# A change to a kernel

A Trainium2 kernel in raw Bass. Each change is traced through the code before it is run; then its result is given, and at the end why.

## The inputs

From the reference program:

~~~python
kernel_name = 'mk_perceiver_d1_seqx_r4_3489e7'
~~~

The reference program's inputs, by name, type and shape:

~~~text
x: float32 [32, 32, 512]
ctx_512: float32 [32, 257, 128]
L0_xattn_Wq: float32 [2048, 512]
L0_xattn_w_kc_q: float32 [16, 128, 384]
L0_xattn_w_kc_kv: float32 [16, 128, 128]
L0_xattn_W_qr: float32 [16, 384, 64]
L0_xattn_W_kr: float32 [16, 128, 64]
L0_xattn_Wo: float32 [512, 2048]
L0_attn_ln_w: float32 [512]
L0_attn_ln_b: float32 [512]
L0_attn_W_in: float32 [512, 2576]
L0_attn_dt_bias: float32 [16]
L0_attn_A_log: float32 [16]
L0_attn_D: float32 [16]
L0_attn_norm_w: float32 [1024]
L0_attn_W_out: float32 [1024, 512]
L0_attn_fc1_w: float32 [512, 2048]
L0_attn_fc1_b: float32 [2048]
L0_attn_fc2_w: float32 [2048, 512]
L0_attn_fc2_b: float32 [512]
L0_ffn_gate_weight: float32 [8, 512]
L0_ffn_gate_w: float32 [8, 352, 512]
L0_ffn_up_w: float32 [8, 352, 512]
L0_ffn_down_w: float32 [8, 512, 352]
L0_ffn_sh_gate_w: float32 [704, 512]
L0_ffn_sh_up_w: float32 [704, 512]
L0_ffn_sh_down_w: float32 [512, 704]
~~~

## The kernel

This version passes the check below. Parts that the changes do not touch are left out, as marked.

~~~python
from contextlib import ExitStack
import concourse.bass as bass
from concourse import mybir
F32 = mybir.dt.float32
F32R = mybir.dt.float32r
U32 = mybir.dt.uint32
ALU = mybir.AluOpType
ACT = mybir.ActivationFunctionType
AX_X = mybir.AxisListType.X
P = 128
B, S, D = 32, 32, 512
L = 257
TOK = B * S
TT = TOK // P
DC = D // P
# ... lines 16 to 22 left out
def wait(e, sem, value):
    if isinstance(value, int) and value <= 0:
        return
    e.wait_ge(sem, value)
# ... lines 27 to 33 left out
    def sb(self, name, shape, dt=F32):
        return self.ctx.enter_context(self.nc.sbuf_tensor(f"{self.tag}_{name}", shape, dt))
# ... lines 36 to 46 left out
def phase_context_tail(nc, d, g):
    with ExitStack() as ctx:
# ... lines 49 to 51 left out
        loaded, rotated, split, turned_T = (n.sem(x) for x in ("loaded", "rotated", "split", "turned_T"))
# ... lines 53 to 55 left out
        def _(sp):
# ... lines 57 to 62 left out
            sp.wait_ge(split, 2)
            for r, part in enumerate((hi, lo, hi)):
                sp.dma_start(d["tail_rows"][:, r, :], part[:].bitcast(F32)).then_inc(g["tail_stored"], 16)
        @block.vector
        def _(v):
# ... lines 68 to 74 left out
            v.tensor_copy(hi[:], turned[:]).then_inc(split, 1)
            v.wait_ge(split, 1)
            v.tensor_tensor(lo[:], turned[:], hi[:].bitcast(F32), ALU.subtract).then_inc(split, 1)
            v.wait_ge(turned_T, 1)
            for c in range(2):
                v.tensor_copy(g["tailT_hi"][:, :, c], ps[:, 0, 0:B]).then_inc(split, 1)
            v.wait_ge(split, 4)
            for c in range(2):
                v.tensor_tensor(g["tailT_lo"][:, :, c], ps[:, 0, 0:B], g["tailT_hi"][:, :, 0].bitcast(F32),
                                ALU.subtract).then_inc(split, 1)
# ... lines 85 to 88 left out
class Norm:
# ... lines 90 to 168 left out
    def high_parts(self, act):
        if self.affine:
            act.wait_ge(self.wb_in, 16)
        for t in range(TT):
            act.wait_ge(self.transposed, t + 1)
            src = self.bank(t)
            if self.affine:
                for c in range(DC):
                    act.activation(self.affine[1][:, t, c, :], src[:, c, :], ACT.Identity, scale=self.wb[:, 0, c:c + 1],
# ... lines 178 to 180 left out
            act.activation(self.g["xT_hi"][:, :, t * P:(t + 1) * P], src, ACT.Copy).then_inc(self.hi_done, 1)
def phase_heads(nc, d, g, q, G_hi, G_lo):
    psum, xT_hi, xT_lo = g["psum"], g["xT_hi"], g["xT_lo"]
    M1, M2, CB, GB, QB = 0, 1, 2, 3, 4
    with ExitStack() as ctx:
        n = Names(nc, ctx, "heads")
        norm = Norm(n, g, q, loaded=g["x_loaded"])
        wq = n.sb("wq", [P, 2, D])
# ... lines 189 to 192 left out
        woT = n.sb("woT", [P, 2, D])
# ... lines 194 to 269 left out
        def _(act):
            def step(h, p):
                act.wait_ge(m1_ready, h + 1)
                wait(act, m2_ready, h)
                act.activation(m1[:], psum[0:R, M1, 0:P], ACT.Copy).then_inc(m1_kept, 1)
                act.wait_ge(c_ready, h + 1)
                wait(act, q_ready, 2 * (h - 1))
                act.activation(C_hi[:, p, :, :], psum[:, CB, :].rearrange("p (c k) -> p c k", c=DC),
                               ACT.Copy).then_inc(c_hi_kept, 1)
# ... lines 279 to 285 left out
        def _(v):
# ... lines 287 to 302 left out
            def split_cg(h, p):
# ... lines 304 to 307 left out
                gcols = bass.ds(h * D, D)
# ... lines 309 to 323 left out
def phase_attention(nc, d, g, q, G_hi, G_lo):
# ... lines 325 to 327 left out
    NJ = HS // P
    KVB = 4
    with ExitStack() as ctx:
# ... lines 331 to 342 left out
        total, scale = n.sb("total", [P, 2, NJ]), n.sb("scale", [P, 2, NJ])
# ... lines 344 to 346 left out
        S_ = n.sem
        tables, raw_in, rot, rot_mid, tail_in = S_("tables"), S_("raw_in"), S_("rot"), S_("rot_mid"), [S_(f"tail_in{i}") for i in range(KVB)]
        rot_a, tail_cols = S_("rot_a"), S_("tail_cols")
        kvT_ready, kvT_hi_ok, kvT_ok, kv_hi_ok, kv_ok = (S_(x) for x in ("kvT_ready", "kvT_hi_ok", "kvT_ok", "kv_hi_ok", "kv_ok"))
        q_hi_ok, q_ok = S_("q_hi_ok"), S_("q_ok")
        sc_ready, low_ok, exp_ok, inv_ok, pr_ok, p_split, p_tail = (S_(x) for x in (
            "sc_ready", "low_ok", "exp_ok", "inv_ok", "pr_ok", "p_split", "p_tail"))
        pt_ready, pt_hi_ok, pt_ok, ptail_ok = (S_(x) for x in ("pt_ready", "pt_hi_ok", "pt_ok", "ptail_ok"))
        c_ready, c_hi_ok, c_ok, o_ready, o_ok = (S_(x) for x in ("c_ready", "c_hi_ok", "c_ok", "o_ready", "o_ok"))
        stats_ok = S_("stats_ok")
# ... lines 357 to 430 left out
        def _(pe):
# ... lines 432 to 469 left out
            def output(t):
                pe.wait_ge(c_ok, BPT * (t + 1))
                pe.wait_ge(pt_ok, 2 * (BPT * (t + 1) + 1) if not isinstance(t, int) else min(2 * (BPT * (t + 1) + 1), 2 * B))
                for h in range(H):
                    m = passes(pe, psum[:, PT0, :], cT_hi[:, h, :], cT_lo[:, h, :], G_hi[:, h * D:(h + 1) * D],
                               G_lo[:, h * D:(h + 1) * D], h == 0, h == H - 1)
# ... lines 476 to 496 left out
        def _(act):
            def prepare(b, u):
# ... lines 499 to 501 left out
                act.activation(kvT_hi[:, p, 0:2 * P], psum[:, KT, 0:2 * P], ACT.Copy).then_inc(kvT_hi_ok, 1)
            def queries_hi(b, u):
                wait(act, sc_ready, NJ * (b - 1))
                act.activation(q_hi[:, u % 2, :], q[:, b, :], ACT.Copy).then_inc(q_hi_ok, 1)
            def context_rows_hi(b, u):
                act.wait_ge(rot, b + 1)
                wait(act, c_ready, b - KVB + 1)
                act.activation(kv_hi[:, u, :, :], kvr[:, u % 2, :, :], ACT.Copy).then_inc(kv_hi_ok, 1)
# ... lines 510 to 517 left out
            def probs_hi(b, u):
                act.wait_ge(pt_ready, b + 1)
                wait(act, c_ready, b)
                act.activation(pT_tail[:], psum[0:3, KT, :], ACT.Copy).then_inc(ptail_ok, 1)
                for c in range(2):
                    act.activation(pT_hi[:, c, :], psum[:, PT0 + c, :], ACT.Copy).then_inc(pt_hi_ok, 1)
            def context_hi(b, u):
# ... lines 525 to 527 left out
                act.activation(cT_hi[:, :, u * S:(u + 1) * S], psum[:, CT, :].rearrange("p (h s) -> p h s", s=S),
                               ACT.Copy).then_inc(c_hi_ok, 1)
# ... lines 530 to 549 left out
        def _(v):
# ... lines 551 to 560 left out
            def normalise(b, u):
                p = u % 2
                for j in range(NJ):
                    if j % 2 == 0:
                        pair = slice(j, j + 2)
                        v.wait_ge(exp_ok, NJ * b + j + 2)
                        v.reciprocal(scale[:, p, pair], total[:, p, pair]).then_inc(inv_ok, 1)
                        v.wait_ge(inv_ok, 2 * b + j // 2 + 1)
                    v.tensor_scalar(pr[:, p, j, 0:L], pr[:, p, j, 0:L], scale[:, p, j:j + 1], None,
# ... lines 570 to 611 left out
DI, HD, NST, NH, NX = 1024, 64, 64, 16, 4
REP = NH // NX
ZC = DI // P
FEATS = 2 * ZC + 4
Z0, C0, X0, B0 = 0, ZC, 2 * ZC, 2 * ZC + 2
LOW = 32
TINY = 2.0 ** -126
def project_programs(nc, n, d, g, mlp, feat, bias, cumS):
# ... lines 620 to 700 left out
    def split_hi(act, k, p):
        act.wait_ge(loaded[p], 16 * (k // 2 + 1) if isinstance(k, int) else 8 * (k - p) + 16)
        wait(act, f_ready, 2 * (k - 1))
        act.activation(w_hi[:, :, slot[p]], raw[:, :, slot[p]], ACT.Copy).then_inc(w_hi_ok, 1)
# ... lines 705 to 708 left out
    def scalar(act):
# ... lines 710 to 714 left out
        def keep(k, p):
            for half in range(NHALF):
                act.wait_ge(f_ready, 2 * k + half + 1)
                act.activation(feat[:, bass.ds(k, 1), half * HALF:(half + 1) * HALF],
                               psum[:, 2 * p + half:2 * p + half + 1, :], ACT.Copy).then_inc(f_kept, 1)
        for k in range(ZC):
            keep_z(k, k % 2)
            split_hi(act, k + 2, k % 2)
            if k == 0:
                act.wait_ge(dtT_ready, 1)
                act.activation(dtT, psum[0:NH, DTT:DTT + NHALF, :], ACT.Copy).then_inc(dtT_ok, 1)
            if k == 1:
# ... lines 727 to 729 left out
                act.activation(u[:], mag[:], ACT.Exp, scale=-1.0).then_inc(a_chain, 1)
# ... lines 731 to 734 left out
        with act.Fori(ZC // 2, FEATS // 2 - 1) as i:
# ... lines 736 to 740 left out
    def split(v, k, p):
        v.wait_ge(w_hi_ok, k + 1)
        v.tensor_tensor(w_lo[:, :, slot[p]], raw[:, :, slot[p]], w_hi[:, :, slot[p]].bitcast(F32),
                        ALU.subtract).then_inc(w_ok, 1)
    def vector_first(v):
        split(v, 0, 0)
        split(v, 1, 1)
# ... lines 748 to 751 left out
    def vector(v):
# ... lines 753 to 787 left out
            v.tensor_copy(cumT_hi, both).then_inc(cumT_hi_ok, 1)
            v.wait_ge(cumT_hi_ok, 1)
            v.tensor_copy(cumS[0:NH, :], cumT_hi[0:NH, :].bitcast(F32)).then_inc(cumS_ok, 1)
            v.tensor_tensor(cumS[LOW:LOW + NH, :], both[LOW:LOW + NH, :], cumT_hi[LOW:LOW + NH, :].bitcast(F32),
                            ALU.subtract).then_inc(cumS_ok, 1)
        for k in range(2, EARLY):
            split(v, k, k % 2)
            if k == 3:
                dt_path()
            if k == 5:
                keep_cum()
            if k == 7:
                split_cumT()
        with v.Fori(EARLY // 2, FEATS // 2) as i:
            split(v, 2 * i, 0)
            split(v, 2 * i + 1, 1)
    made = Parts()
    made.sync_first, made.scalar_first, made.vector_first = sync_first, scalar_first, vector_first
    made.sync, made.gpsimd, made.tensor, made.scalar, made.vector = sync, gpsimd, tensor, scalar, vector
    return made
DT_STEPS = 14
def phase_scan(nc, d, g, feat, bias, cumS):
    psum, ident, x = g["psum"], g["ident"], g["x"]
# ... lines 811 to 817 stand in the diff
        masks, ident_r = n.sb("masks", [P, REP, P], F32R), n.sb("ident_r", [P, P], F32R)
        pick = n.sb("pick", [P, NH], F32R)
        ones = n.sb("ones", [P, 2])
        power, ms, rs = n.sb("power", [P, 1]), n.sb("ms", [P, 2]), n.sb("rs", [P, 2])
        zeros = n.sb("zeros", [P, D])
        C_hi, C_lo = n.sb("C_hi", [P, 2, ZC, P], F32R), n.sb("C_lo", [P, 2, ZC, P], F32R)
        B_hi, B_lo = n.sb("B_hi", [P, 2, 2, P], F32R), n.sb("B_lo", [P, 2, 2, P], F32R)
        xs, tbias = n.sb("xs", [P, 2, P]), n.sb("tbias", [P, 2, NH])
        xt_hi, xt_lo = n.sb("xt_hi", [P, 2, 2 * P], F32R), n.sb("xt_lo", [P, 2, 2 * P], F32R)
        E = n.sb("E", [P, 2, REP, P])
        W_hi, W_lo = n.sb("W_hi", [P, 2, REP, P], F32R), n.sb("W_lo", [P, 2, REP, P], F32R)
        skip = n.sb("skip", [P, 2, REP, P])
        y = n.sb("y", [P, 2, REP, P])
# ... lines 831 to 837 stand in the diff
            "cb_hi_ok", "cb_ok", "xs_ok", "tbias_ok", "xt_ready", "xt_hi_ok", "xt_ok"))
        cu_ready, s_ready, e_ok, w_ok, whi_ok, wlo_ok, skip_ok = (S_(k) for k in (
            "cu_ready", "s_ready", "e_ok", "w_ok", "whi_ok", "wlo_ok", "skip_ok"))
        y_ready, yd_ok, yg_ok, sq_ok, yhi_ok, ylo_ok = (S_(k) for k in ("y_ready", "yd_ok", "yg_ok", "sq_ok", "yhi_ok", "ylo_ok"))
        ss_ready, ms_ok, rs_ok, o_ready, o_ok = (S_(k) for k in ("ss_ready", "ms_ok", "rs_ok", "o_ready", "o_ok"))
        block = ctx.enter_context(nc.Block())
        def run(e, slot):
            for t in range(3):
                for k in range(NX):
                    slot(t, t % 2, k)
            with e.Fori(1, TT // 2 - 1) as i:
                for k in range(NX):
                    slot(2 * i + 1, 1, k)
                for k in range(NX):
                    slot(2 * i + 2, 0, k)
            for k in range(NX):
                slot(TT - 1, 1, k)
        def ahead(f, t, p, k, steps):
            c, k = divmod(k + steps, NX)
            if not (isinstance(t, int) and t + c >= TT):
                f(t + c, (p + c) % 2, k)
        def another(t):
# ... lines 860 to 872 stand in the diff
                sp.dma_start(rows, zeros[:].rearrange("p (o k) -> p o k", o=1).to_broadcast([P, SLOTS // P, D])).then_inc(zeroed, 16)
            sp.wait_ge(zeroed, 16 * NT)
        @block.gpsimd
        def _(pool):
            pool.memset(power[:], -0.5).then_inc(set_up, 1)
            pool.memset(ones[:], 1.0).then_inc(set_up, 1)
            pool.memset(zeros[:], 0.0).then_inc(zero_set, 1)
            def copy_x(t):
                wait(pool, xt_ready, t)
                wait(pool, skip_ok, 2 * t)
                pool.tensor_copy(xs[:], feat[:, X0:X0 + 2, bass.ds(t * P, P)]).then_inc(xs_ok, 1)
            def split_cb(t, p):
                pool.wait_ge(cb_hi_ok, 2 * t + 1)
                pool.tensor_tensor(C_lo[:, p, :, :], feat[:, C0:C0 + ZC, bass.ds(t * P, P)], C_hi[:, p, :, :].bitcast(F32),
                                   ALU.subtract).then_inc(cb_ok, 1)
                pool.wait_ge(cb_hi_ok, 2 * t + 2)
                pool.tensor_tensor(B_lo[:, p, :, :], feat[:, B0:B0 + 2, bass.ds(t * P, P)], B_hi[:, p, :, :].bitcast(F32),
                                   ALU.subtract).then_inc(cb_ok, 1)
            def skip_path(t, m):
                wait(pool, yg_ok, 2 * t + m - 1)
                pool.wait_ge(xs_ok, t + 1)
                pool.tensor_tensor(skip[:, m, :, :], xs[:, m, :].rearrange("p (o t) -> p o t", o=1).to_broadcast([P, REP, P]),
                                   feat[:, REP * m:REP * (m + 1), bass.ds(t * P, P)], ALU.mult).then_inc(skip_ok, 1)
# ... lines 896 to 906 left out
            def slot(t, p, k):
                if k == 0 and earlier(t):
                    fold_squares(t - 1, 1)
                if k == 0 and another(t):
                    split_cb(t + 1, 1 - p)
                if k == 1:
                    skip_path(t, 1)
                    if another(t):
                        copy_x(t + 1)
                if k == 2 and earlier(t):
                    root(t - 1, 1 - p)
                if k == 3:
                    fold_squares(t, 0)
                if k == 3 and another(t):
                    skip_path(t + 1, 0)
            copy_x(0)
            split_cb(0, 0)
            skip_path(0, 0)
            pool.wait_ge(set_up, 2)
            run(pool, slot)
            fold_squares(TT - 1, 1)
            root(TT - 1, 1)
# ... lines 929 to 936 stand in the diff
                act.activation(B_hi[:, p, :, :], feat[:, B0:B0 + 2, bass.ds(t * P, P)], ACT.Copy).then_inc(cb_hi_ok, 1)
            def x_hi(t, p):
                act.wait_ge(xt_ready, t + 1)
                wait(act, y_ready, NX * (t - 1))
                act.activation(xt_hi[:, p, :], psum[:, MB, 0:2 * P], ACT.Copy).then_inc(xt_hi_ok, 1)
            def exponentials(t, p, k):
                act.wait_ge(cu_ready, NX * t + k + 1)
                act.wait_ge(tbias_ok, t + 1)
                wait(act, wlo_ok, NX * t + k - 1)
                for j in range(REP):
                    h = k * REP + j
                    i = act.activation(E[:, k % 2, j, :], psum[:, CU + k % 2, j * P:(j + 1) * P], ACT.Exp,
                                       bias=tbias[:, p, h:h + 1])
                i.then_inc(e_ok, 1)
            def weights_hi(t, p, k):
                act.wait_ge(w_ok, NX * t + k + 1)
                wait(act, y_ready, NX * t + k - 1)
                act.activation(W_hi[:, k % 2, :, :], E[:, k % 2, :, :], ACT.Copy).then_inc(whi_ok, 1)
            def gated(t, m):
                act.wait_ge(yg_ok, 2 * t + m + 1)
                wait(act, o_ready, 2 * t + m - 1)
                act.activation(y_hi[:, REP * m:REP * (m + 1), :], y[:, m, :, :], ACT.Copy).then_inc(yhi_ok, 1)
                wait(act, fold_ok, 2 * t + m - 1)
                act.activation(sq[:, REP * m:REP * (m + 1), :], y[:, m, :, :], ACT.Square).then_inc(sq_ok, 1)
            def slot(t, p, k):
                ahead(exponentials, t, p, k, 2)
                ahead(weights_hi, t, p, k, 1)
# ... lines 964 to 976 stand in the diff
                    if another(t):
                        x_hi(t + 1, 1 - p)
            cb_hi(0, 0)
            x_hi(0, 0)
            exponentials(0, 0, 0)
            weights_hi(0, 0, 0)
            exponentials(0, 0, 1)
            act.wait_ge(consts, 48)
            run(act, slot)
            gated(TT - 1, 1)
        @block.vector
        def _(v):
            v.wait_ge(consts, 48)
            v.tensor_tensor(pick[:], ident[:, 0:NH], ident[:, LOW:LOW + NH], ALU.add).then_inc(consts_r, 1)
            v.tensor_copy(ident_r[:], ident[:]).then_inc(consts_r, 1)
            for j in range(REP):
# ... lines 993 to 999 stand in the diff
                v.tensor_copy(tbias[:, p:p + 1, :], bias[:, bass.ds(t, 1), :]).then_inc(tbias_ok, 1)
            def x_lo(t, p):
                v.wait_ge(xt_hi_ok, t + 1)
                v.tensor_tensor(xt_lo[:, p, :], psum[:, MB, 0:2 * P], xt_hi[:, p, :].bitcast(F32), ALU.subtract).then_inc(xt_ok, 1)
            def weigh(t, p, k):
                v.wait_ge(e_ok, NX * t + k + 1)
                v.wait_ge(s_ready, NX * t + k + 1)
                v.tensor_tensor(E[:, k % 2, :, :], psum[:, SB + k % 2, :].rearrange("p (j t) -> p j t", j=REP),
                                E[:, k % 2, :, :], ALU.mult).then_inc(w_ok, 1)
            def weights_lo(t, p, k):
                v.wait_ge(whi_ok, NX * t + k + 1)
                v.tensor_tensor(W_lo[:, k % 2, :, :], E[:, k % 2, :, :], W_hi[:, k % 2, :, :].bitcast(F32),
                                ALU.subtract).then_inc(wlo_ok, 1)
            def gate(t, m):
                v.wait_ge(y_ready, NX * t + 2 * m + 2)
                wait(v, sq_ok, 2 * t + m - 1)
                wait(v, ylo_ok, 2 * t + m - 1)
                for r in range(2):
                    rows = slice(64 * r, 64 * (r + 1))
                    i = v.tensor_tensor(y[rows, m, :, :], psum[rows, YB + r, :].rearrange("p (j t) -> p j t", j=REP),
                                        feat[rows, REP * m:REP * (m + 1), bass.ds(t * P, P)], ALU.mult)
                i.then_inc(yd_ok, 1)
# ... lines 1022 to 1028 left out
            def gated_lo(t, m):
                v.wait_ge(yhi_ok, 2 * t + m + 1)
                v.tensor_tensor(y_lo[:, REP * m:REP * (m + 1), :], y[:, m, :, :],
                                y_hi[:, REP * m:REP * (m + 1), :].bitcast(F32), ALU.subtract).then_inc(ylo_ok, 1)
            def mean_square(t, p):
                v.wait_ge(ss_ready, t + 1)
                v.tensor_scalar(ms[:, p:p + 1], psum[:, MB, 256:257], 1.0 / DI, EPS, ALU.mult, ALU.add).then_inc(ms_ok, 1)
            def add_to_x(t, p):
                v.wait_ge(o_ready, 2 * (t + 1))
                v.wait_ge(rs_ok, t + 1)
                v.scalar_tensor_tensor(out=x[:, bass.ds(t, 1), :], in0=psum[:, OB:OB + 1, :], scalar=rs[:, p:p + 1],
                                       in1=x[:, bass.ds(t, 1), :], op0=ALU.mult, op1=ALU.add).then_inc(o_ok, 1)
            def statistics(t):
                v.wait_ge(o_ok, t + 1)
                v.bn_stats(g["stats"][:, bass.ds(t, 1), :], x[:, bass.ds(t, 1), :]).then_inc(stats_ok, 1)
            def slot(t, p, k):
                ahead(weigh, t, p, k, 1)
                if k == 0 and another(t):
                    tile_bias(t + 1, 1 - p)
                if k == 0 and earlier(t):
                    gate(t - 1, 1)
                if k == 2:
                    gate(t, 0)
# ... lines 1052 to 1059 stand in the diff
                if k == 1 and earlier(t):
                    mean_square(t - 1, 1 - p)
                if k == 2:
                    gated_lo(t, 0)
                if k == 3 and another(t):
                    x_lo(t + 1, 1 - p)
                if k == 3 and earlier(t):
                    statistics(t - 1)
            tile_bias(0, 0)
            x_lo(0, 0)
            weigh(0, 0, 0)
            weights_lo(0, 0, 0)
            run(v, slot)
            gate(TT - 1, 1)
            gated_lo(TT - 1, 1)
            mean_square(TT - 1, 1)
            add_to_x(TT - 1, 1)
            statistics(TT - 1)
        @block.tensor
        def _(pe):
            def transpose_x(t):
                pe.wait_ge(xs_ok, t + 1)
                wait(pe, ms_ok, t - 1)
# ... lines 1083 to 1108 left out
            def project(t, m):
# ... lines 1110 to 1112 left out
                for c in range(REP * m, REP * (m + 1)):
                    i = passes(pe, psum[:, OB, :], y_hi[:, c, :], y_lo[:, c, :], wo_hi[:, c, :], wo_lo[:, c, :],
                               c == 0, c == ZC - 1)
# ... lines 1116 to 1122 left out
            def slot(t, p, k):
# ... lines 1124 to 1128 left out
                if k == 1 and earlier(t):
                    squares(t - 1)
                    project(t - 1, 1)
                if k == 3:
                    if not earlier(t):
                        pe.wait_ge(wo_ok, ZC)
                    project(t, 0)
            pe.wait_ge(set_up, 2)
# ... lines 1137 to 1147 left out
def phase_ffn(nc, d, g, tag, groups, widths, gated, w1_names, w2_name, tok_w=None, bias=None,
              make_norm=None, make_route=None, make_after=None):
    psum, x, xT_hi, xT_lo = g["psum"], g["x"], g["xT_hi"], g["xT_lo"]
    NC, F, NW = len(widths), sum(widths), len(w1_names)
    UP, DN = 0, 4
    with ExitStack() as ctx:
        n = Names(nc, ctx, tag)
        raw1 = n.sb("raw1", [P, NW, DC, F])
        raw2 = n.sb("raw2", [P, NC, D])
        w1_hi, w1_lo = n.sb("w1_hi", [P, 2, NW, DC, F], F32R), n.sb("w1_lo", [P, 2, NW, DC, F], F32R)
        w2_hi, w2_lo = n.sb("w2_hi", [P, 2, NC, D], F32R), n.sb("w2_lo", [P, 2, NC, D], F32R)
# ... lines 1159 to 1164 left out
        S_ = n.sem
        bias_in, in1, in2 = S_("bias_in"), S_("in1"), S_("in2")
        w_hi_ok, w_ok, side_ok = S_("w_hi_ok"), S_("w_ok"), S_("side_ok")
        up_ready, act_ok, hh_ok, hhi_ok, h_ok = S_("up_ready"), S_("act_ok"), S_("hh_ok"), S_("hhi_ok"), S_("h_ok")
        dn_ready, dn_ok = S_("dn_ready"), S_("dn_ok")
        NWS = NW + 1
        U = NC * NHALF
        UB = 4 // NW
        norm = make_norm(n)
        route = make_route(n) if make_route else None
        after = None
# ... lines 1176 to 1221 left out
        def _(act):
            def split(k, p):
                act.wait_ge(in1, 16 * NW * (k + 1))
                wait(act, dn_ready, TT * (k - 1))
                for i in range(NW):
                    act.activation(w1_hi[:, p, i, :, :], raw1[:, i, :, :], ACT.Copy).then_inc(w_hi_ok, 1)
                act.wait_ge(in2, 16 * NC * (k + 1))
                full = sum(1 for wd in widths if wd == P)
                last = act.activation(w2_hi[:, p, 0:full, :], raw2[:, 0:full, :], ACT.Copy)
                if full < NC:
                    last = act.activation(w2_hi[0:widths[-1], p, full, :], raw2[0:widths[-1], full, :], ACT.Copy)
                last.then_inc(w_hi_ok, 1)
            def half_step(k, p, half):
                for c, wd in enumerate(widths):
# ... lines 1236 to 1250 left out
                    act.activation(h_hi[0:wd, c, half * HALF:(half + 1) * HALF], hh[0:wd, m % 2, :],
                                   ACT.Copy).then_inc(hhi_ok, 1)
                    if route and is_first(k) and m == 0:
                        route.scalar(act)
            def group(k, p):
                half_step(k, p, 0)
                if not is_last(k):
                    split(k + 1, 1 - p)
                elif after:
                    after.scalar_first(act)
                half_step(k, p, 1)
            if norm.affine:
                split(0, 0)
                norm.high_parts(act)
            else:
                norm.high_parts(act)
                split(0, 0)
# ... lines 1268 to 1273 left out
        def _(v):
            def split(k, p):
                if tok_w is not None:
                    wait(v, dn_ok, TT * (k - 1))
                    if not is_first(k):
                        v.wait_ge(route.done, 1 if isinstance(k, int) and k < NSH else 2)
                    v.tensor_copy(side[:, p, :], tok_w[:, :, bass.ds(k, 1)]).then_inc(side_ok, 1)
                else:
                    if isinstance(k, int) and k == 0:
                        v.wait_ge(bias_in, 16)
                    wait(v, act_ok, U * (k - 1))
                    v.tensor_copy(side[:, p, 0:NC], b_all[:, bass.ds(k, 1), :]).then_inc(side_ok, 1)
                for i in range(NW):
                    v.wait_ge(w_hi_ok, NWS * k + i + 1)
                    v.tensor_tensor(w1_lo[:, p, i, :, :], raw1[:, i, :, :], w1_hi[:, p, i, :, :].bitcast(F32),
                                    ALU.subtract).then_inc(w_ok, 1)
                v.wait_ge(w_hi_ok, NWS * (k + 1))
                full = sum(1 for wd in widths if wd == P)
                last = v.tensor_tensor(w2_lo[:, p, 0:full, :], raw2[:, 0:full, :], w2_hi[:, p, 0:full, :].bitcast(F32),
                                       ALU.subtract)
                if full < NC:
                    wd = widths[-1]
                    last = v.tensor_tensor(w2_lo[0:wd, p, full, :], raw2[0:wd, full, :], w2_hi[0:wd, p, full, :].bitcast(F32),
                                           ALU.subtract)
                last.then_inc(w_ok, 1)
            def half_step(k, p, half):
                for c, wd in enumerate(widths):
# ... lines 1301 to 1309 left out
                    if route and is_first(k):
                        route.section(v, m)
# ... lines 1312 to 1321 left out
            def group(k, p):
                half_step(k, p, 0)
                if not is_last(k):
                    split(k + 1, 1 - p)
                elif after:
# ... lines 1327 to 1335 left out
            split(0, 0)
# ... lines 1337 to 1340 left out
        def _(pe):
            def group(k, p):
                pe.wait_ge(w_ok, NWS * (k + 1))
                for half in range(NHALF):
# ... lines 1345 to 1348 left out
                    for c, wd in enumerate(widths):
                        m = half * NC + c
                        wait(pe, hh_ok if gated else act_ok, U * k + m - UB + 1)
                        for i in range(NW):
# ... lines 1353 to 1378 left out
NE, NG, FE, NSH, TOP = 8, 4, 352, 2, 2
NEX = NE + NSH
WD = [P, P, FE - 2 * P]
NC = len(WD)
SLOTS = 256
NT = (TOP * TOK + NE * (SLOTS - 1)) // SLOTS
EXT = TOK // SLOTS
def route_programs(n, d, g):
# ... lines 1387 to 1390 left out
    before = n.sb("before", [P, NE, NE])
    steps_of = n.sb("steps_of", [P, NE, EXT])
    tile_no = n.sb("tile_no", [P, NT, NE])
    earlier = n.sb("earlier", [P, 2, P])
# ... lines 1395 to 1401 left out
    slot_f, slot, weight = n.sb("slot_f", [P, TOP, TT]), n.sb("slot", [P, TOP, TT], U32), n.sb("weight", [P, TOP, TT])
# ... lines 1403 to 1405 left out
    loaded, split, ready, chain, exp_ok = (n.sem(k) for k in ("gate_loaded", "gate_split", "logits", "chain", "exp_ok"))
    chosen_ok, pos_ready, pos_kept, expert_ok, slot_ok, weight_ok = (n.sem(k) for k in (
        "chosen_ok", "pos_ready", "pos_kept", "expert_ok", "slot_ok", "weight_ok"))
    def sync(sp):
        for dst, src in ((gw, "gate_weight"), (before, "before"), (steps_of, "steps_of"), (tile_no, "tile_no"), (earlier, "earlier")):
            sp.dma_start(dst[:], d[src]).then_inc(loaded, 16)
    def tensor_first(pe):
        pe.wait_ge(split, 2)
# ... lines 1414 to 1418 left out
        m.then_inc(lgT_ready, 1)
    def tensor(pe, m):
        if m == 0:
            pe.wait_ge(lgT_ok, 1)
            for t in range(TT):
                i = pe.transpose(psum[:, LB, t * NE:(t + 1) * NE], lgT[:, t // 4, (t % 4) * P:(t % 4 + 1) * P], g["ident"][0:NE, 0:NE])
            i.then_inc(ready, 1)
        if m == 2:
            pe.wait_ge(chosen_ok, 1)
            for r in range(2):
                i = pe.matmul(psum[:, LB, r * TT * NE:(r + 1) * TT * NE], earlier[:, r, :], chosen[:].rearrange("p t e -> p (t e)"),
                              start=True, stop=True)
            i.then_inc(pos_ready, 1)
    def scalar_first(act):
        act.wait_ge(lgT_ready, 1)
        act.activation(lgT, psum[0:NE, LTB:LTB + NHALF, :], ACT.Copy).then_inc(lgT_ok, 1)
    def scalar(act):
        act.wait_ge(chain, 2)
        act.activation(lg[:], lg[:], ACT.Exp).then_inc(exp_ok, 1)
    def vector_first(v):
        v.wait_ge(loaded, 80)
        v.tensor_copy(gw_hi[:], gw[:]).then_inc(split, 1)
        v.wait_ge(split, 1)
# ... lines 1442 to 1452 stand in the diff
            instruction.then_inc(chain, 1)
            v.wait_ge(chain, steps[0])
        def per_tile(a, m):
            return a.rearrange("p (t o) -> p t o", o=1).to_broadcast([P, TT, m])
        def compare(s, m):
            other = s[:].rearrange("p t (o f) -> p t o f", o=1).to_broadcast([P, TT, m, m])
            own = s[:].rearrange("p t (e o) -> p t e o", o=1).to_broadcast([P, TT, m, m])
            low = before[:, 0:m, 0:m].rearrange("p (o e) f -> p o e f", o=1).to_broadcast([P, TT, m, m])
            link(v.tensor_tensor(gt[:, :, 0:m, 0:m], other, own, ALU.is_gt))
            link(v.tensor_tensor(eq[:, :, 0:m, 0:m], other, own, ALU.is_equal))
            link(v.tensor_tensor(eq[:, :, 0:m, 0:m], eq[:, :, 0:m, 0:m], low, ALU.mult))
        def fewer_than_two(out, m):
            a, b = gt[:, :, 0:m, 0:m], eq[:, :, 0:m, 0:m]
            link(v.tensor_tensor(a, a, b, ALU.add))
            link(v.tensor_reduce(out[:], a, AX_X, ALU.add))
            return v.tensor_scalar(out[:], out[:], float(TOP), None, ALU.is_lt)
        grouped = "p t (g e) -> p t g e"
        if m == 0:
            v.wait_ge(ready, 1)
            logits = psum[:, LB, 0:TT * NE].rearrange("p (t e) -> p t e", e=NE)
            link(v.tensor_reduce(best[:], logits, AX_X, ALU.max))
            link(v.tensor_tensor(lg[:], logits, per_tile(best[:], NE), ALU.subtract))
# ... lines 1475 to 1520 left out
        if m == 5:
            for i in range(TOP):
# ... lines 1523 to 1532 left out
def phase_moe(nc, d, g):
    psum, x = g["psum"], g["x"]
    UP, DN, XB = 0, 4, 6
    with ExitStack() as ctx:
# ... lines 1537 to 1539 left out
        raw1, raw2 = n.sb("raw1", [P, 2, DC, FE]), n.sb("raw2", [P, NC, D])
        w1_hi, w1_lo = n.sb("w1_hi", [P, 2, 2, DC, FE], F32R), n.sb("w1_lo", [P, 2, 2, DC, FE], F32R)
        w2_hi, w2_lo = n.sb("w2_hi", [P, 2, NC, D], F32R), n.sb("w2_lo", [P, 2, NC, D], F32R)
# ... lines 1543 to 1545 left out
        rows = n.sb("rows", [P, TT, D])
        SR = SLOTS // P
        S_ = n.sem
        in1, in2, w_hi_ok, w_ok = [S_("in_gate"), S_("in_up")], S_("in2"), S_("w_hi_ok"), S_("w_ok")
        up_s, act_s, hh_s, hhi_s, h_s, dn_ready, dn_ok = (S_(k) for k in ("up_s", "act_s", "hh_s", "hhi_s", "h_s", "dn_ready", "dn_ok"))
        up_t, act_t, hh_t, hhi_t, h_t, y_ready, y_ok = (S_(k) for k in ("up_t", "act_t", "hh_t", "hhi_t", "h_t", "y_ready", "y_ok"))
        scattered, x_in, xt_ready, xhi_ok, xlo_ok = S_("scattered"), [S_("x_in0"), S_("x_in1")], S_("xt_ready"), S_("xhi_ok"), S_("xlo_ok")
        y_stored, back, added, stored = [S_("y_stored0"), S_("y_stored1")], [S_(f"back{i}") for i in range(TT)], S_("added"), S_("stored")
# ... lines 1554 to 1556 left out
        NW = 3
# ... lines 1558 to 1570 left out
        def _(sp):
            def load(k, e):
                for i, name in enumerate(("eg", "eu")):
                    wait(sp, w_ok, NW * (k - 1) + i + 1)
                    sp.dma_start(raw1[:, i, :, :], d[name][e]).then_inc(in1[i], 16)
                wait(sp, w_ok, NW * k)
# ... lines 1577 to 1588 left out
            sp.wait_ge(scattered, 16 * TOP * TT)
# ... lines 1590 to 1603 left out
        def _(pool):
# ... lines 1605 to 1607 left out
            for t in range(TT):
                for i in range(TOP):
# ... lines 1610 to 1619 left out
            for t in range(TT):
                for i in range(TOP):
                    r = (TOP * t + i) % TT
                    wait(pool, added, TOP * t + i - TT + 1)
# ... lines 1624 to 1626 left out
        def _(pe):
            def shared(s):
                k, p = s * LAST, 0
                pe.wait_ge(w_ok, NW * (k + 1))
# ... lines 1631 to 1666 left out
            def step(j, q):
                p = 1 - q
                pe.wait_ge(w_ok, NW * (j + 1) + 2)
# ... lines 1670 to 1683 left out
                pe.wait_ge(w_ok, NW * (j + 2))
# ... lines 1685 to 1700 left out
        def piece_free(e, k, p):
            if isinstance(k, int) and k == 2:
                e.wait_ge(dn_ready, TT)
            elif not isinstance(k, int) or k > 2:
                e.wait_ge(y_ready, k - 2)
        @block.scalar
        def _(act):
            def split(k, p, i):
                if i == 0:
                    piece_free(act, k, p)
                if i < 2:
                    act.wait_ge(in1[i], 16 * (k + 1))
                    act.activation(w1_hi[:, p, i, :, :], raw1[:, i, :, :], ACT.Copy).then_inc(w_hi_ok, 1)
                else:
                    act.wait_ge(in2, 32 * (k + 1))
                    act.activation(w2_hi[:, p, 0:2, :], raw2[:, 0:2, :], ACT.Copy)
                    act.activation(w2_hi[0:WD[2], p, 2, :], raw2[0:WD[2], 2, :], ACT.Copy).then_inc(w_hi_ok, 1)
            def shared(s):
                for m in range(U):
# ... lines 1720 to 1727 left out
                    act.activation(h_hi[0:wd, c, half * HALF:(half + 1) * HALF], hh[0:wd, m % 2, :], ACT.Copy).then_inc(hhi_s, 1)
                    if not s and m == 0:
                        route.scalar(act)
            def rows_hi(j, q):
                act.wait_ge(xt_ready, j + 1)
                wait(act, y_ready, j - 1)
                act.activation(tT_hi[:, q, :, :], psum[:, XB:XB + 2, :].rearrange("p b (c k) -> p (b c) k", k=SLOTS),
                               ACT.Copy).then_inc(xhi_ok, 1)
            def step(j, q):
                p = 1 - q
                for c, wd in enumerate(WD):
                    if c < 2:
                        split(j + 2, 1 - p, c)
# ... lines 1741 to 1750 left out
                    act.activation(h_hi[0:wd, c, q * SLOTS:(q + 1) * SLOTS], hh[0:wd, b, 0:SLOTS], ACT.Copy).then_inc(hhi_t, 1)
                if exists(j + 1):
                    rows_hi(j + 1, 1 - q)
                split(j + 2, 1 - p, 2)
            norm.high_parts(act)
            for i in range(NW):
                split(0, 0, i)
            route.scalar_first(act)
            shared(0)
            for i in range(NW):
                split(1, 1, i)
# ... lines 1762 to 1765 left out
        def _(v):
            def split(k, p, i):
                if i == 0:
                    piece_free(v, k, p)
                v.wait_ge(w_hi_ok, NW * k + i + 1)
                if i < 2:
                    v.tensor_tensor(w1_lo[:, p, i, :, :], raw1[:, i, :, :], w1_hi[:, p, i, :, :].bitcast(F32), ALU.subtract).then_inc(w_ok, 1)
                else:
                    v.tensor_tensor(w2_lo[:, p, 0:2, :], raw2[:, 0:2, :], w2_hi[:, p, 0:2, :].bitcast(F32), ALU.subtract)
                    v.tensor_tensor(w2_lo[0:WD[2], p, 2, :], raw2[0:WD[2], 2, :], w2_hi[0:WD[2], p, 2, :].bitcast(F32),
                                    ALU.subtract).then_inc(w_ok, 1)
            def shared(s):
                for m in range(U):
                    half, c = divmod(m, NC)
                    wd = WD[c]
                    v.wait_ge(act_s, U * s + m + 1)
                    wait(v, h_s, U * s + m - 1)
                    v.tensor_tensor(hh[0:wd, m % 2, :], s1[0:wd, m % 2, :], psum[0:wd, UP + 2 * (m % 2) + 1, :], ALU.mult).then_inc(hh_s, 1)
                    v.wait_ge(hhi_s, U * s + m + 1)
                    v.tensor_tensor(h_lo[0:wd, c, half * HALF:(half + 1) * HALF], hh[0:wd, m % 2, :],
                                    h_hi[0:wd, c, half * HALF:(half + 1) * HALF].bitcast(F32), ALU.subtract).then_inc(h_s, 1)
                    if not s:
# ... lines 1788 to 1798 stand in the diff
                    for i in range(TOP):
                        r = (TOP * t + i) % TT
                        v.wait_ge(back[r], 16 * (1 + (TOP * t + i) // TT))
                        wait(v, added, TOP * t + i)
                        v.scalar_tensor_tensor(out=x[:, t, :], in0=rows[:, r, :], scalar=route.weight[:, i, t:t + 1],
                                               in1=x[:, t, :], op0=ALU.mult, op1=ALU.add).then_inc(added, 1)
            def rows_lo(j, q):
                v.wait_ge(xhi_ok, j + 1)
                v.tensor_tensor(tT_lo[:, q, :, :], psum[:, XB:XB + 2, :].rearrange("p b (c k) -> p (b c) k", k=SLOTS),
                                tT_hi[:, q, :, :].bitcast(F32), ALU.subtract).then_inc(xlo_ok, 1)
            def keep_results(j, q):
                v.wait_ge(y_ready, j + 1)
                wait(v, y_stored[q], 8 * (j - q))
                v.tensor_copy(rows[:, TT // 2 + SR * q:TT // 2 + SR * (q + 1), :], psum[:, DN:DN + SR, :]).then_inc(y_ok, 1)
            def step(j, q):
                p = 1 - q
                if not isinstance(j, int) or j > 0:
                    keep_results(j - 1, 1 - q)
                for c, wd in enumerate(WD):
                    if c < 2:
                        split(j + 2, 1 - p, c)
                    m, b = NC * j + c, (q + c) % 2
                    v.wait_ge(act_t, m + 1)
                    wait(v, h_t, m - 1)
                    v.tensor_tensor(hh[0:wd, b, 0:SLOTS], s1[0:wd, b, 0:SLOTS], psum[0:wd, UP + c, SLOTS:2 * SLOTS],
                                    ALU.mult).then_inc(hh_t, 1)
                    v.wait_ge(hhi_t, m + 1)
                    v.tensor_tensor(h_lo[0:wd, c, q * SLOTS:(q + 1) * SLOTS], hh[0:wd, b, 0:SLOTS],
                                    h_hi[0:wd, c, q * SLOTS:(q + 1) * SLOTS].bitcast(F32), ALU.subtract).then_inc(h_t, 1)
                if exists(j + 1):
                    rows_lo(j + 1, 1 - q)
                split(j + 2, 1 - p, 2)
            norm.statistics(v)
            norm.normalise(v)
            route.vector_first(v)
# ... lines 1834 to 1841 stand in the diff
            shared(1)
def phase_rest(nc, d, g):
    with ExitStack() as mix:
        a = Names(nc, mix, "mix")
        feat = a.sb("feat", [P, FEATS, TOK])
        bias, cumS = a.sb("bias", [P, TT, NH]), a.sb("cumS", [P, TOK], F32R)
        with ExitStack() as inner:
            m = Names(nc, inner, "second")
            g["xT_hi"], g["xT_lo"] = m.sb("xT_hi", [P, DC, TOK], F32R), m.sb("xT_lo", [P, DC, TOK], F32R)
            once, twice, scaled = (feat[:, TT // 2 * i:TT // 2 * (i + 1), :].rearrange("p f (a k) -> p (f a) k", k=D) for i in range(3))
            phase_ffn(nc, d, g, "mlp", MG, [P] * MC, False, ["fc1"], "fc2", bias="fc1_b",
                      make_norm=lambda n: Norm(n, g, twice, affine=(once, scaled.rearrange("p t (c k) -> p t c k", k=P), d["ln_wb"])),
                      make_after=lambda n, mlp: project_programs(nc, n, d, g, mlp, feat, bias, cumS))
        phase_scan(nc, d, g, feat, bias, cumS)
    phase_moe(nc, d, g)
def more_layout(w):
    import numpy as np
    f32 = np.float32
    def chunk_k(a):
        return a.reshape(DC, P, -1).transpose(1, 0, 2)
    w_in = w["L0_attn_W_in"]
    o = np.cumsum([0, DI, NX * HD, NX * NST, DI, NH])
    z, xb, bp, cp, dtw = (w_in[:, o[i]:o[i + 1]] for i in range(5))
# ... lines 1865 to 1870 left out
    return {
# ... lines 1872 to 1879 left out
        "w_out": w["L0_attn_W_out"][cols],
        "fc1": w["L0_attn_fc1_w"].reshape(DC, P, MG, MC * P).transpose(2, 1, 0, 3),
        "fc1_b": w["L0_attn_fc1_b"].reshape(MG, MC, P).transpose(2, 0, 1),
        "fc2": w["L0_attn_fc2_w"].reshape(MG, MC * P, D),
        "fc2_b": np.tile(w["L0_attn_fc2_b"], (P, 1)),
        "gate_weight": chunk_k(w["L0_ffn_gate_weight"].T),
        "before": np.tile((np.arange(NE)[None, :] < np.arange(NE)[:, None]).astype(f32)[None], (P, 1, 1)),
        "steps_of": np.tile(np.arange(EXT, dtype=f32) * SLOTS, (P, NE, 1)),
        "tile_no": np.tile(np.arange(NT, dtype=f32)[None, :, None], (P, 1, NE)),
        "earlier": np.stack([(t[:, None] < t[None, :]).astype(f32), np.ones((P, P), f32)], 1),
        "eg": experts_in(w["L0_ffn_gate_w"], w["L0_ffn_sh_gate_w"]),
        "eu": experts_in(w["L0_ffn_up_w"], w["L0_ffn_sh_up_w"]),
        "ed": np.concatenate([w["L0_ffn_sh_down_w"].T.reshape(NSH, FE, D), w["L0_ffn_down_w"].transpose(0, 2, 1)]),
    }
def experts_in(routed, shared):
    import numpy as np
    a = np.concatenate([shared.reshape(NSH, FE, D), routed])
    return a.transpose(0, 2, 1).reshape(NEX, DC, P, FE).transpose(0, 2, 1, 3)
def build(nc, d):
    SEMAPHORES.clear()
    with ExitStack() as top:
        n = Names(nc, top, "all")
        d["tail_rows"] = nc.dram_tensor("tail_rows", [B, 3, P], F32, kind="Internal").ap()
        d["slot_rows"], d["slot_out"] = (nc.dram_tensor(k, [NT * SLOTS, D], F32, kind="Internal").ap() for k in ("slot_rows", "slot_out"))
        g = {"psum": top.enter_context(nc.psum_tensor("psum", [P, 8, 512], F32)),
             "x": n.sb("x", [P, TT, D]), "ident": n.sb("ident", [P, P]), "stats": n.sb("stats", [P, TT, 6]),
# ... lines 1906 to 1908 left out
        with ExitStack() as ctx:
            a = Names(nc, ctx, "q")
            q = a.sb("q", [P, B, HS])
            G_hi, G_lo = a.sb("G_hi", [P, H * D], F32R), a.sb("G_lo", [P, H * D], F32R)
# ... lines 1913 to 1919 left out
def kernel(**inputs):
# ... lines 1921 to 1929 left out
    t = {
        "x": w["x"].reshape(TOK, D),
# ... lines 1932 to 1949 left out
    d["out"] = nc.dram_tensor("out", (TOK, D), F32, kind="ExternalOutput").ap()
    build(nc, d)
    r = run(nc, [arrays], core_ids=[0])
    return r.results[0]["out"].reshape(B, S, D)
~~~

## The check

Each version is built for the chip and then run in the instruction-level simulator with its race detector on. The run must end, and the outputs must be finite and agree with the reference within bounds. A version can fail by a data race, a semaphore race, a deadlock, NaN or inf, wrong values, a read of memory that it has not written, or a refusal by the build. The simulator fills memory that was never written with NaN and refuses most reads of bytes that still belong to an earlier tile.

## Change 1, to the kernel above

~~~diff
--- before.py
+++ after.py
@@ -811,7 +811,8 @@
     CU, SB, YB, OB, MB = 0, 2, 4, 6, 7
     with ExitStack() as ctx:
         n = Names(nc, ctx, "scan")
-        wo_raw = n.sb("wo_raw", [P, 2, D])
+        WR = 3
+        wo_raw = n.sb("wo_raw", [P, WR, D])
         wo_hi, wo_lo = n.sb("wo_hi", [P, ZC, D], F32R), n.sb("wo_lo", [P, ZC, D], F32R)
         nw, dcol = n.sb("nw", [P, ZC]), n.sb("dcol", [P, ZC])
         mask = n.sb("mask", [P, P])
@@ -831,7 +832,7 @@
         sq, folded = n.sb("sq", [P, ZC, P]), n.sb("folded", [P, 2, P])
         y_hi, y_lo = n.sb("y_hi", [P, ZC, P], F32R), n.sb("y_lo", [P, ZC, P], F32R)
         S_ = n.sem
-        consts, wo_in, wo_hi_ok, wo_ok, set_up = S_("consts"), [S_("wo_in0"), S_("wo_in1")], S_("wo_hi_ok"), S_("wo_ok"), S_("set_up")
+        consts, wo_in, wo_hi_ok, wo_ok, set_up = S_("consts"), [S_(f"wo_in{i}") for i in range(WR)], S_("wo_hi_ok"), S_("wo_ok"), S_("set_up")
         consts_r = S_("consts_r")
         pair_ok, fold_ok, zero_set, zeroed, stats_ok = S_("pair_ok"), S_("fold_ok"), S_("zero_set"), S_("zeroed"), S_("stats_ok")
         cb_hi_ok, cb_ok, xs_ok, tbias_ok, xt_ready, xt_hi_ok, xt_ok = (S_(k) for k in (
@@ -860,13 +861,15 @@
             return not (isinstance(t, int) and t == TT - 1)
         def earlier(t):
             return not (isinstance(t, int) and t == 0)
+        def out_chunks(k):
+            return range(k * 3, min(k * 3 + 3, ZC))
         @block.sync
         def _(sp):
             for dst, src in ((nw[:], d["norm_w"]), (dcol[:], d["d_skip"]), (mask[:], d["mask"])):
                 sp.dma_start(dst, src).then_inc(consts, 16)
             for c in range(ZC):
-                wait(sp, wo_ok, c - 1)
-                sp.dma_start(wo_raw[:, c % 2, :], d["w_out"][c]).then_inc(wo_in[c % 2], 16)
+                wait(sp, wo_ok, c - WR + 1)
+                sp.dma_start(wo_raw[:, c % WR, :], d["w_out"][c]).then_inc(wo_in[c % WR], 16)
             sp.wait_ge(zero_set, 1)
             for c in range(NT):
                 rows = d["slot_rows"][c * SLOTS:(c + 1) * SLOTS, :].rearrange("(a p) k -> p a k", p=P)
@@ -929,8 +932,8 @@
         @block.scalar
         def _(act):
             def out_weight(c):
-                act.wait_ge(wo_in[c % 2], 16 * (c // 2 + 1))
-                act.activation(wo_hi[:, c, :], wo_raw[:, c % 2, :], ACT.Copy, scale=nw[:, c:c + 1]).then_inc(wo_hi_ok, 1)
+                act.wait_ge(wo_in[c % WR], 16 * (c // WR + 1))
+                act.activation(wo_hi[:, c, :], wo_raw[:, c % WR, :], ACT.Copy, scale=nw[:, c:c + 1]).then_inc(wo_hi_ok, 1)
             def cb_hi(t, p):
                 wait(act, s_ready, NX * (t - 1))
                 act.activation(C_hi[:, p, :, :], feat[:, C0:C0 + ZC, bass.ds(t * P, P)], ACT.Copy).then_inc(cb_hi_ok, 1)
@@ -964,13 +967,10 @@
                 if k == 0:
                     if earlier(t):
                         gated(t - 1, 1)
-                    else:
-                        for c in range(ZC // 2):
-                            out_weight(c)
                     if another(t):
                         cb_hi(t + 1, 1 - p)
-                if k == 1 and not earlier(t):
-                    for c in range(ZC // 2, ZC):
+                if not earlier(t) and k < 3:
+                    for c in out_chunks(k):
                         out_weight(c)
                 if k == 2:
                     gated(t, 0)
@@ -993,7 +993,7 @@
                 v.tensor_copy(masks[:, j, :], mask[:]).then_inc(consts_r, 1)
             def out_weight(c):
                 v.wait_ge(wo_hi_ok, c + 1)
-                v.scalar_tensor_tensor(out=wo_lo[:, c, :], in0=wo_raw[:, c % 2, :], scalar=nw[:, c:c + 1],
+                v.scalar_tensor_tensor(out=wo_lo[:, c, :], in0=wo_raw[:, c % WR, :], scalar=nw[:, c:c + 1],
                                        in1=wo_hi[:, c, :].bitcast(F32), op0=ALU.mult, op1=ALU.subtract).then_inc(wo_ok, 1)
             def tile_bias(t, p):
                 wait(v, e_ok, NX * (t - 1))
@@ -1052,8 +1052,8 @@
                 if k == 2 and earlier(t):
                     add_to_x(t - 1, 1 - p)
                 ahead(weights_lo, t, p, k, 1)
-                if not earlier(t) and k < 2:
-                    for c in range(k * ZC // 2, (k + 1) * ZC // 2):
+                if not earlier(t) and k < 3:
+                    for c in out_chunks(k):
                         out_weight(c)
                 if k == 0 and earlier(t):
                     gated_lo(t - 1, 1)
@@ -1442,11 +1442,8 @@
         v.tensor_tensor(gw_lo[:], gw[:], gw_hi[:].bitcast(F32), ALU.subtract).then_inc(split, 1)
     steps = [0]
     def vector(v, m):
-        if m == 0:
-            section(v, 0)
-            section(v, 1)
-        elif m < 5:
-            section(v, m + 1)
+        for part in ((0, 1), (2,), (3, 4), (5,), (), ())[m]:
+            section(v, part)
     def section(v, m):
         def link(instruction):
             steps[0] += 1
@@ -1788,11 +1785,15 @@
                         route.vector(v, m)
                     if s and m == NC - 1:
                         add_back(0, TT // 2)
-                if s:
-                    add_back(TT // 2, TT)
                 for t in range(TT):
                     v.wait_ge(dn_ready, TT * s + t + 1)
+                    if s:
+                        v.wait_ge(added, TOP * (t + 1))
                     v.tensor_tensor(x[:, t, :], x[:, t, :], psum[:, DN + t % 4, :], ALU.add).then_inc(dn_ok, 1)
+                    if s and t < TT // 2:
+                        add_back(TT // 2 + t, TT // 2 + t + 1)
+                    if not s and t % 2 and t // 2 < NW:
+                        split(1, 1, t // 2)
             def add_back(t0, t1):
                 v.wait_ge(route.weight_ok, TOP)
                 for t in range(t0, t1):
@@ -1834,8 +1835,6 @@
             for i in range(NW):
                 split(0, 0, i)
             shared(0)
-            for i in range(NW):
-                split(1, 1, i)
             rows_lo(0, 0)
             tiles(v, step)
             keep_results(NT - 1, (NT - 1) % 2)
~~~

### Trace

1. The hunks in order.
 - `phase_scan`: `wo_raw` grows from `[P, 2, D]` to `[P, 3, D]`.
 - `wo_in` becomes three semaphores.
 - `out_chunks(k)` is new; the `w_out` DMAs use slot `c % 3` and wait for `wo_ok >= c - 2`.
 - Scalar `out_weight` uses the new slot and count.
 - The scalar loop now runs in slots k = 0, 1, 2 of t = 0.
 - Vector `out_weight` uses the new slot.
 - The vector loop is split over the same k.
 - Route: sections 3 and 4 both run at m = 2, section 5 at m = 3.
 - `shared`: the second half of `add_back` moves into the down loop, which gains `added` waits and, for s = 0, `split(1, 1, i)`.
 - The `split(1, 1, i)` loop after `shared(0)` is removed.

2. Space in `phase_scan`, whose tiles are all printed.
 - Weights and constants: `wo_raw` 6144, `wo_hi`/`wo_lo` 32768, `nw`/`dcol` 64, `mask` 512, `masks` 2048, `ident_r` 512, `pick`, `ones`, `power`, `ms` and `rs` 92, `zeros` 2048.
 - Working tiles: C 16384, B 4096, `xs` 1024, `tbias` 128, `xt` 4096, E 4096, W 8192, `skip` 4096, `y` 4096, `sq` 4096, `folded` 1024, `y_hi`/`y_lo` 8192. The sum is 103708 bytes.
 - Outside: `feat` 20·1024·4 = 81920, `bias` 512, `cumS` 4096, `x` 16384, `ident` 512, `stats` 192, which is 103616. Total: 207324.
 - The Trainium skill gives about 208 KiB usable per partition, so about 5500 bytes remain. Lines 1906 to 1908 hold a few more tiles of `g`; `tailT_hi` and `tailT_lo` are indexed as 32 × 2 words, about 512 bytes together. The printed part fits; the remainder is unseen.

3. Ring of three. Is a slot overwritten while it is still read? For c = 0, 1, 2 the `wait` argument is -2, -1, 0 and is skipped. c = 3 goes to slot 0 and waits for `wo_ok >= 1`, so chunk 0 has been split by the vector engine. That engine waited for `wo_hi_ok >= 1`, so scalar had finished reading too. c = 5 waits for 3; c = 7 (slot 1) waits for 5, so chunk 4 is done. `wait(sp, wo_ok, c - WR + 1)` closes it.

4. Counts on `wo_in`. Scalar waits for `16 * (c // 3 + 1)` on `wo_in[c % 3]`: c = 0 needs 16 on sem 0, c = 3 needs 32, c = 6 needs 48, c = 7 needs 48 on sem 1, c = 5 needs 32 on sem 2. Could two DMAs be in flight on one semaphore and fill each other's counts, as the skill's DMA page warns? DMA c + 3 is issued only after `wo_ok >= c + 1`, which follows full arrival of c. No.

5. `out_chunks`: with ZC = 8 these are 0-2, 3-5 and 6-7, identical on both engines and in order. t is an int 0 only in the unrolled part; a loop register makes `earlier(t)` true. `nw` is covered by `wait_ge(consts, 48)` on both engines before `run`.

6. Deadlock in t = 0?
 - Scalar slot 0 does exponentials(0,2) (`wlo_ok >= 1`, met before `run`), weights_hi(0,1) (`w_ok >= 2`, the first act of vector slot 0), then chunks 0-2. Vector slot 0 does weigh(0,1), weights_lo(0,1), then chunks 0-2.
 - In scalar slot 1, exponentials(0,3) needs `wlo_ok >= 2`, which precedes vector's chunks. weights_hi(0,2) needs weigh(0,2) in vector slot 1, reached once scalar has made `wo_hi_ok` 3. Chunk 5's DMA needs `wo_ok` 3. All are met.
 - In slot 2, chunks 6 and 7 need DMAs gated by `wo_ok` 4 and 5, from vector slot 1. Vector runs gate(0,0) before its chunks and gated_lo(0,0) after; scalar runs gated(0,0) after its chunks. Orders agree.

7. The tensor engine waits for `wo_ok >= ZC` at k = 3. That now depends on slot 2 of scalar and vector, hence on `cu_ready` 5 and `s_ready` 4. Could the tensor engine owe those later than this wait? `project(t, 0)` in the same place reads `y_hi` and `y_lo` of m = 0, made by gated(0,0) and gated_lo(0,0) in those same slots, behind the same exponentials and weigh calls. The new wait therefore reaches no further than those operands already do. The waits in 1110 to 1112 are left out.

8. Route. The tuple has six entries and U = 3 · 2 = 6, so m = 0..5 index safely; sections still run 0 to 5 in order, so `steps` and scalar's `chain >= 2` keep their values. Does section 4 at m = 2 wait for something its own engine must later release? The tensor engine's `tensor(pe, 2)` waits for `chosen_ok`. Before vector reaches the m = 2 route call it has made h_s = 3 and hh_s = 3, enough for up(2) or up(3). Section 2 precedes section 4 on the queue, so its `chosen_ok` is already issued. A wait for `pos_ready` also orders the write that increments `chosen_ok`. Lines 1475 to 1520 are left out.

9. `shared(0)` with embedded splits. t = 1, 3, 5 call `split(1, 1, 0..2)`, the same three as the removed loop and in the same order, so `w_ok` values 4 to 6 keep their meaning. `piece_free` does nothing for k = 1. The waits are `w_hi_ok >= 4, 5, 6`; scalar makes them right after its `shared(0)`, whose m loop vector has already outlasted through `hhi_s >= 6`. Scalar's inputs come from `load(1, …)`, whose printed waits are `w_ok` 1, 2 and 3 from split 0. No down product of s = 0 is in that chain, so a tensor engine held on `dn_ok` cannot close a cycle. Destinations are half p = 1, while `shared(0)` uses p = 0.

10. `shared(1)`. `add_back(0, 4)` at m = 2 issues 8 additions. At t = 0 `added >= 2` is met; then add_back(4,5) issues additions 9 and 10. At t = 3 `added >= 8` is met and additions 15 and 16 follow. At t = 4, 5, 6, 7 the waits are 10, 12, 14, 16, all already issued. Gather number 8 waits for `added >= 1`, number 15 for 8: no cycle with `back[r]`.

11. Is x ordered? The skill says the vector DRAIN does not make a same-engine read after write safe. `v.wait_ge(added, TOP * (t + 1))` now stands before each read of x[:, t], so row t holds both expert terms. The following add_back touches row 4 + t only, with its own `added` chain. An output store keyed to `dn_ok` still sees the last write of row t, as nothing writes that row afterwards.

12. Weighing. No cycle, miscounted wait or overwritten slot appears. The riskiest new access is the down addition reading x[:, t] between interleaved `add_back` calls, closed by `v.wait_ge(added, TOP * (t + 1))`. The residual doubt is the merged sections 3 and 4, whose bodies are unseen, and the few KiB of space. The forecast is a pass.

Verdict before the run: it passes the check (chance of passing: 86 in 100).

### Result

The version passed the check.

## Why change 1 passed

A near version failed with a data race:

~~~text
RaceCondition: Single-core race (core 0)
READ(all_x) without proper synchronization with prior op WRITE(all_x) which is DVE instruction #1450, but this READ is only synchronized with DVE instructions through #1449.
[cut]
~~~

From that version to this one:

~~~diff
--- before.py
+++ after.py
@@ -1788,4 +1788,6 @@
                 for t in range(TT):
                     v.wait_ge(dn_ready, TT * s + t + 1)
+                    if s:
+                        v.wait_ge(added, TOP * (t + 1))
                     v.tensor_tensor(x[:, t, :], x[:, t, :], psum[:, DN + t % 4, :], ALU.add).then_inc(dn_ok, 1)
                     if s and t < TT // 2:
~~~

Rule, from the skill's vector page and the message: queue order does not make a vector read safe after a vector write to the same bytes.

The weak spot is row 7 of `x`. In `shared(1)` the call `add_back(TT // 2 + t, …)` at t = 3 issues additions 15 and 16. Addition 16 waits only for `added` 15, and in the near version nothing waits for 16 before t = 7 reads row 7. Rows 0 to 6 are covered by the waits inside `add_back`.

The message fits: a read of `all_x` ordered through DVE #1449 but not #1450. Likely those are additions 15 and 16 and the read is the down addition at t = 7; the message does not name it. `v.wait_ge(added, TOP * (t + 1))` requires 16 there.

In the old kernel all sixteen additions preceded the down loop. A `dn_ready` for a reused bank `DN + t % 4` probably followed a later `dn_ok`, and so covered addition 16. The tensor lines are left out, so this is likely only. After the move, `dn_ready` for t = 7 need reach back only to the down addition at t = 3, issued before addition 16.

On a chip. No chip run of this version is shown, and a pass in the simulator leaves that open.

The trace in hindsight. The forecast was right. Step 11 decided it, and step 12 named the same line, `v.wait_ge(added, TOP * (t + 1))`; the near run confirms that it is needed. Neither step showed that the wait matters at t = 7, where 16 is required and the inner chain gives only 15. The space total 207324, the `wo_in` counts, the six-entry route tuple and additions 9 to 16 recount correctly. Steps 2, 7 and 8 rested partly on left-out lines: the other tiles of `g`, the waits in `project`, the section bodies. The pass settles the space doubt, and in the simulator the order of the merged sections 3 and 4.

To carry over. When a block of read-modify-write additions is interleaved with a later same-engine read of the same rows, check the last addition: a chain where each waits for its predecessor leaves the final one unwaited, and a wait through another engine may no longer reach it.
